# A change to a kernel

A Trainium2 kernel in raw Bass for eight cores. Each change is traced through the code before it is run; then its result is given, and at the end why.

## The inputs

From the reference program:

~~~python
kernel_name = 'mk_sandwich_d1_jaxref_1024_fbf93a'
def setup_inputs(seed: int = 0):
    np.random.seed(seed)
    _w = jnp.asarray
    def _L0_attn_setup():
        import jax, jax.numpy as jnp
        import numpy as np
        SHIFTS = (-32, -16, -4, -1, 1, 4, 16, 32)
        LN_EPS = 1e-05
        key = jax.random.key(seed)
        k_x, k_g, k_v, k_gm, k_bt = jax.random.split(key, 5)
        B, L, D = (4, 4096, 1024)
        n = len(SHIFTS) + 1
        scale = 1.0 / np.sqrt(D)
        x = jax.random.normal(k_x, (B, L, D), dtype=jnp.float32)
        gate_W = jax.random.normal(k_g, (n * D, D), dtype=jnp.float32) * scale
        value_W = jax.random.normal(k_v, (D, D), dtype=jnp.float32) * scale
        gamma = jnp.ones((D,), dtype=jnp.float32)
        beta = jnp.zeros((D,), dtype=jnp.float32)
        return {'x': x, 'gate_W': gate_W, 'value_W': value_W, 'gamma': gamma, 'beta': beta}
    _L0_attn_in = _L0_attn_setup()
    def _L0_ffn_setup():
        import jax, jax.numpy as jnp
        import numpy as np
        B, S, D_MODEL, D_HIDDEN = (4, 2048, 1024, 4096)
        def act_quant(x):
            scale = 127.0 / jnp.clip(jnp.max(jnp.abs(x), axis=-1, keepdims=True), 1e-05)
            return jnp.clip(jnp.round(x * scale), -128, 127) / scale
        def weight_quant(w):
            scale = 1.0 / jnp.clip(jnp.mean(jnp.abs(w)), 1e-05)
            return jnp.clip(jnp.round(w * scale), -1, 1) / scale
        def bit_linear(x, w):
            xq = x + jax.lax.stop_gradient(act_quant(x) - x)
            wq = w + jax.lax.stop_gradient(weight_quant(w) - w)
            return jnp.einsum('bsd,hd->bsh', xq, wq)
        def depthwise_conv1d(x_bcl, w, b):
            y = jax.lax.conv_general_dilated(x_bcl, w, window_strides=(1,), padding=[(1, 1)], dimension_numbers=('NCH', 'OIH', 'NCH'), feature_group_count=x_bcl.shape[1])
            return y + b[None, :, None]
        key = jax.random.key(seed)
        ks = jax.random.split(key, 5)
        lim1 = 1.0 / np.sqrt(D_MODEL)
        lim2 = 1.0 / np.sqrt(D_HIDDEN)
        limc = 1.0 / np.sqrt(3.0)
        return {'x': jax.random.normal(ks[0], (B, S, D_MODEL), dtype=jnp.float32), 'w1': jax.random.uniform(ks[1], (D_HIDDEN, D_MODEL), jnp.float32, -lim1, lim1), 'conv_w': jax.random.uniform(ks[2], (D_HIDDEN, 1, 3), jnp.float32, -limc, limc), 'conv_b': jax.random.uniform(ks[3], (D_HIDDEN,), jnp.float32, -limc, limc), 'w2': jax.random.uniform(ks[4], (D_MODEL, D_HIDDEN), jnp.float32, -lim2, lim2)}
    _L0_ffn_in = _L0_ffn_setup()
    _d = {
        "L0_attn_x": _L0_attn_in["x"],
        "L0_attn_gate_W": _L0_attn_in["gate_W"],
        "L0_attn_value_W": _L0_attn_in["value_W"],
        "L0_attn_gamma": _L0_attn_in["gamma"],
        "L0_attn_beta": _L0_attn_in["beta"],
        "L0_ffn_w1": _L0_ffn_in["w1"],
        "L0_ffn_conv_w": _L0_ffn_in["conv_w"],
        "L0_ffn_conv_b": _L0_ffn_in["conv_b"],
        "L0_ffn_w2": _L0_ffn_in["w2"],
    }
    _x0 = _d["L0_attn_x"]
    _d["L0_attn_x"] = jax.random.normal(jax.random.fold_in(jax.random.key(seed), 1), (4, 8192, 1024), dtype=_x0.dtype)
    del _x0
    return _d
~~~

## The kernel

This version passes the check below. Parts that the changes do not touch are left out, as marked.

~~~python
import contextlib
import numpy as np
import ml_dtypes
import concourse.bass as bass
import concourse.mybir as mybir
from concourse.bass_utils import run_bass_kernel_spmd
F32 = mybir.dt.float32
BF16 = mybir.dt.bfloat16
I16 = mybir.dt.int16
U16 = mybir.dt.uint16
F8 = mybir.dt.float8e4
ALU = mybir.AluOpType
AF = mybir.ActivationFunctionType
AX = mybir.AxisListType
B, SEQ, D = 4, 8192, 1024
DC = D // 128
H = 4096
HC = H // 128
NJ = 9
SHIFTS = [0, -32, -16, -4, -1, 1, 4, 16, 32]
LN_EPS = 1e-5
MAGIC = 1.5 * 2.0 ** 23
CT = 4096
NT = CT // 128
XR = CT + 128
HALO = NT
KR = CT + 16
V_ORDER = [HALO] + list(range(NT))
NV = len(V_ORDER)
NSTART = 10
GROUPS = [list(range(8)) + [HALO]] + [list(range(8 * g, 8 * g + 8)) for g in range(1, 4)]
V_POS = [list(range(NSTART))] + [[8 * g + 2 + i for i in range(8) if 8 * g + 2 + i < NV] for g in range(1, 4)]
NU = 10 * len(GROUPS)
STEPS = []
USTART = []
V_STEP = {}
G_STEP = {}
G_NUM = []
_q0 = 0
for _g, _tiles in enumerate(GROUPS):
    USTART.append(len(STEPS))
    for _k in V_POS[_g]:
        V_STEP[_k] = len(STEPS)
# ... lines 44 to 46 left out
        for _i, _t in enumerate(_tiles):
# ... lines 48 to 51 left out
NS = len(STEPS)
USTART.append(NS)
TP_BEFORE = {0: [0, 1, 2]}
for _k in range(3, NSTART):
    TP_BEFORE[_k - 2] = [_k]
for _g in range(1, 4):
    for _i, _k in enumerate(V_POS[_g]):
        _s = G_STEP[_g - 1, NJ - 1, _i + 2] if _i < 6 else USTART[10 * _g] + _i - 6
        TP_BEFORE.setdefault(_s, []).append(_k)
P_NUM = {}
T_NUM = {}
VR_NUM = {}
VR_USER = []
_p = 0
for _s in range(NS):
    for _k in TP_BEFORE.get(_s, ()):
        T_NUM[_k] = _p
        _p += 1
        if _k >= NSTART:
            VR_NUM["t", _k] = len(VR_USER)
            VR_USER.append(("t", _k))
    P_NUM[_s] = _p
    _p += 1
    if STEPS[_s][0] == "g":
        VR_NUM["g", _s] = len(VR_USER)
        VR_USER.append(("g", _s))
NPS = _p
P_OFF = (2 - NPS) % 4
def bank(p):
    return 2 * ((p + P_OFF) % 4)
def steps_done(s):
    return P_NUM[s - 1] + 1
def tiles_done(k):
    return T_NUM[k] + 1
NG = len(G_NUM)
NQ = NV
CHAIN_TILE = [t for tiles in GROUPS for t in tiles]
HQ = CHAIN_TILE.index(HALO)
HP, HN = 98, D // 4
CHAIN_OF = {t: q for q, t in enumerate(CHAIN_TILE)}
ADDS = []
for _s in G_NUM:
    ADDS.append((ADDS[-1] if ADDS else 0) + (1 if STEPS[_s][2] else 0))
NACC = 17
SPACE = 7
LAST = [max(n for n in range(NG) if STEPS[G_NUM[n]][5] == q) for q in range(NQ)]
CSTART = [G_STEP[STEPS[G_NUM[n]][1], NJ - 1, 0] + 2 + SPACE * STEPS[G_NUM[n]][3] for n in LAST]
CHAIN_AT = {c: q for q, c in enumerate(CSTART)}
C_SQ_A, C_D1, C_D2, C_SQ_B, C_RES, C_OUT, C_SQ, C_MAX, C_X3, C_K3, C_KOUT = 2, 4, 6, 9, 12, 14, 15, 17, 21, 23, 25
LN_AT = {}
for _g in range(1, 4):
    for _i, _k in enumerate(V_POS[_g]):
        LN_AT[USTART[10 * (_g - 1)] + (12 if _g == 1 else 6) + 8 * _i] = _k
NW = 64
NWF = 4
ABS_AT = {92 + 3 * c // 2: c for c in range(NW)}
T_TOT = max(ABS_AT) + 4
QUANT_AT = {T_TOT + 7 + 7 * c // 4: c for c in range(NW)}
T_QEND = max(QUANT_AT)
F0 = NS
PER = [384] * 10 + [256]
NP = len(PER)
PT0 = [384 * p for p in range(NP)]
NTT = [n // 128 for n in PER]
LAG = 2
W1T = HC * NP
FT = HC * (NP + LAG)
TAIL = 12
def y_done(p, tt):
    return HC * (p + LAG) + (HC * tt + HC - 1) // NTT[p]
Y_TILES = [(p, tt) for p in range(NP) for tt in range(NTT[p])]
Y_AT = {y_done(p, tt): y for y, (p, tt) in enumerate(Y_TILES)}
def build_program():
    nc = bass.Bass("TRN2", target_bir_lowering=False)
    stack = contextlib.ExitStack()
    x_d = nc.dram_tensor("x_tm", [XR, D], F32, kind="ExternalInput").ap()
    gate_d = nc.dram_tensor("gate_prep", [NJ, 128, DC, D], F32, kind="ExternalInput").ap()
    value_d = nc.dram_tensor("value_prep", [128, DC, D], F32, kind="ExternalInput").ap()
    w1_d = nc.dram_tensor("w1_prep", [HC, 128, D], F32, kind="ExternalInput").ap()
    w2_d = nc.dram_tensor("w2_prep", [HC, 128, D], F32, kind="ExternalInput").ap()
    convw_d = nc.dram_tensor("conv_prep", [128, 3 * HC], F32, kind="ExternalInput").ap()
    convb_d = nc.dram_tensor("convb_prep", [128, HC], F32, kind="ExternalInput").ap()
    gamma_d = nc.dram_tensor("gamma_prep", [128, D], F32, kind="ExternalInput").ap()
    beta_d = nc.dram_tensor("beta_prep", [128, D], F32, kind="ExternalInput").ap()
    identf_d = nc.dram_tensor("identf", [128, 128], F32, kind="ExternalInput").ap()
    identb_d = nc.dram_tensor("identb", [128, 128], BF16, kind="ExternalInput").ap()
    onesf_d = nc.dram_tensor("onesf", [128, 128], F32, kind="ExternalInput").ap()
    mask_d = nc.dram_tensor("mask", [2, 1], F32, kind="ExternalInput").ap()
    out_d = nc.dram_tensor("out_tm", [CT, D], F32, kind="ExternalOutput").ap()
    v_d = nc.dram_tensor("v_dram", [XR, D], BF16, kind="Internal").ap()
    x1_d = nc.dram_tensor("x1_dram", [NT, 128, D], BF16, kind="Internal").ap()
    vw_d = nc.dram_tensor("vw_dram", [128, DC, D], BF16, kind="Internal").ap()
    gw_d = nc.dram_tensor("gw_dram", [NJ, 128, DC, D], BF16, kind="Internal").ap()
    x2_d = nc.dram_tensor("x2_dram", [CT, D], F32, kind="Internal").ap()
    k3_d = nc.dram_tensor("k3_dram", [KR, D], BF16, kind="Internal").ap()
    m1_d = nc.dram_tensor("m1_dram", [128, HC, D // 2], BF16, kind="Internal").ap()
    m2_d = nc.dram_tensor("m2_dram", [128, HC, D // 2], BF16, kind="Internal").ap()
    top = [17408]
    def alloc(name, shape, dtype, at=None):
        off = top[0] if at is None else at
        t = nc.alloc_sbuf_tensor_at(name, shape, dtype, offset=off)
        end = off + ((int(np.prod(shape[1:])) * mybir.dt.size(dtype) + 31) & ~31)
        if at is None:
            top[0] = end
        return t, off
    identf, _ = alloc("identf_s", [128, 128], F32)
    identb, _ = alloc("identb_s", [128, 128], BF16)
    onesf, _ = alloc("onesf_s", [128, 128], F32)
    convw, _ = alloc("convw_s", [128, 3 * HC], F32)
    cw, _ = alloc("cw_s", [128, 3 * HC], F32)
    convb, _ = alloc("convb_s", [128, HC], F32)
    mask, _ = alloc("mask_s", [2, 1], F32)
    exps, _ = alloc("exps_s", [128, 12], F32)
    nhalf, half, mone, magic = (exps[:, 3 * i:3 * i + 3] for i in range(4))
    st6, _ = alloc("st6", [128, 4, 12], F32)
    mv_v, _ = alloc("mv_v", [128, NV, 2], F32)
    mv_y, _ = alloc("mv_y", [128, NT, 2], F32)
# ... lines 169 to 172 left out
    hmx, _ = alloc("hmx", [128, NP, 3], F32)
    hM, _ = alloc("hM", [128, NP, 3], F32)
    hR, _ = alloc("hR", [128, NP, 3], F32)
    hS, _ = alloc("hS", [128, NP, 3], F32)
    c2, _ = alloc("c2", [128, NP, 3], F32)
    wpart, _ = alloc("wpart", [128, NW], F32)
    wsum, _ = alloc("wsum", [128, 2], F32)
    wtot, _ = alloc("wtot", [128, 2], F32)
    wmean, _ = alloc("wmean", [128, 2], F32)
    ws, _ = alloc("ws", [128, 2], F32)
    wq2, _ = alloc("wq2", [128, 1], F32)
    gamma, _ = alloc("gamma_s", [128, D], F32)
    beta, _ = alloc("beta_s", [128, D], F32)
    wf, wf_off = alloc("wf", [128, NWF, D], F32)
    gate_t, gate_off = alloc("gate_t", [128, 2, DC, D], BF16)
    x1T, x1_off = alloc("x1T", [128, 9, DC, 128], BF16)
    wq8, _ = alloc("wq8", [128, 4, D], F8)
    xv, xv_off = alloc("xv", [128, D], F32)
    x1b, _ = alloc("x1b", [128, D], BF16)
    hx, _ = alloc("hx", [128, DC, 2], BF16)
    acc, acc_off = alloc("acc", [128, NACC, D], F32)
    acch, _ = alloc("acch", [128, HN], F32, at=top[0])
    top[0] += 2304
    vr, vr_off = alloc("vr", [128, 6, D], BF16)
    gr, _ = alloc("gr", [128, 3, D], BF16)
    pr, _ = alloc("pr", [128, 3, D], BF16)
    xt, _ = alloc("xt", [128, 2, D], F32)
    sq, _ = alloc("sq", [128, D], F32)
    kb, _ = alloc("kb", [128, 2, D], BF16)
    mfin, _ = alloc("mfin", [128, 384], BF16)
    diag, _ = alloc("diag", [128, 3, 128], F32)
    junk, _ = alloc("junk", [128, D], BF16)
    assert top[0] <= 229376, top[0]
    m1_t, _ = alloc("m1_t", [128, HC, D], F8, at=wf_off)
    m2_t, _ = alloc("m2_t", [128, HC, D], F8, at=gate_off + 16384)
# ... lines 208 to 212 left out
    yt, _ = alloc("yt", [128, 2, D], F32, at=acc_off + 14 * 4096)
    cv, _ = alloc("cv", [128, 4, 384], F32, at=xv_off)
    abt, _ = alloc("abt", [128, 4, 384], U16, at=x1_off + 8 * 2048)
    mt, _ = alloc("mt", [128, 4, 384], BF16, at=x1_off + 8 * 2048 + 3072)
    ps = nc.alloc_psum_tensor("ps", [128, 8, 512], F32)
    def semaphore(n):
        return stack.enter_context(nc.semaphore(n))
    def semaphores(n, k):
        return [semaphore(f"{n}{i}") for i in range(k)]
    s_const, s_idb, s_kpad, s_m2l, s_xv, s_x1s, s_gmb = (semaphore(n) for n in ("const", "idb", "kpad", "m2l", "xv", "x1s", "gmb"))
    s_hmv, s_hsu = (semaphore(n) for n in ("hmv", "hsu"))
    s_val, s_xld, s_vst = semaphores("val", 4), semaphores("xld", 6), semaphores("vst", 3)
    s_vld, s_gld, s_gst, s_gsw = semaphores("vld", 6), semaphores("gld", 2), semaphores("gst", 2), semaphores("gsw", 2)
    s_wld, s_wst, s_xt = semaphores("wld", NWF), semaphores("wst", 4), semaphores("xt", 2)
    s_x2st, s_kst, s_m1l, s_k3w = semaphores("x2st", NACC), semaphores("kst", 2), semaphores("m1l", 2), semaphores("k3w", 2)
    s_out = semaphores("outst", 2)
    s_mm, s_wtp, s_w1, s_mtr, s_sbc, s_wmm = (semaphore(n) for n in ("mm", "wtp", "w1", "mtr", "sbc", "wmm"))
    s_ev, s_sqa, s_sqb, s_sqr, s_x3, s_rnd, s_wab, s_wtc, s_wrnd, s_tap, s_silu, s_yev = (
        semaphore(n) for n in ("ev", "sqa", "sqb", "sqr", "x3", "rnd", "wab", "wtc", "wrnd", "tap", "silu", "yev"))
    s_x1b, s_mvv, s_hx, s_bn, s_prod, s_add, s_d1, s_d2, s_p3, s_mx, s_k3 = (
        semaphore(n) for n in ("x1b", "mvv", "hx", "bn", "prod", "add", "d1", "d2", "p3", "mx", "k3"))
    s_wsum, s_wcl, s_wq8, s_st1, s_st2, s_and, s_max, s_fold, s_hmx, s_diag, s_qi, s_qc, s_mvy, s_yad = (
        semaphore(n) for n in ("wsum", "wcl", "wq8", "st1", "st2", "and", "max", "fold", "hmx", "diag", "qi", "qc", "mvy", "yad"))
    s_ini, s_pl, s_rv, s_na, s_nb, s_nc, s_ra, s_rb, s_ab, s_wsc, s_hS, s_yab = (
        semaphore(n) for n in ("ini", "pl", "rv", "na", "nb", "nc", "ra", "rb", "ab", "wsc", "hS", "yab"))
    def v_rows(t):
        return [(16, 0, 48), (CT + 32, 48, 128)] if t == HALO else [(64 + 128 * t, 0, 128)]
    def tile_p(t):
        return 2 if t == HALO else 128
    def token_rows(ap, t, shift):
        if t == HALO:
            return ap[63 + shift:64 + CT + shift + 1:CT + 1, :]
        return ap[64 + 128 * t + shift:192 + 128 * t + shift, :]
    def x1_slot(k):
        return 8 if k == 0 else (k - 1) % 9
    def vr_free(m):
        kind, at = VR_USER[m]
        return (s_mm, tiles_done(at)) if kind == "t" else (s_prod, STEPS[at][6] + 1)
    def vld_done(m):
        return 16 * sum(2 if VR_USER[r][0] == "g" and STEPS[VR_USER[r][1]][4] == HALO else 1 for r in range(m % 6, m + 1, 6))
    def w_chunk(c):
        return w1_d[c] if c < HC else w2_d[c - HC]
    def m_chunk(c):
        return m1_d[:, c, :] if c < HC else m2_d[:, c - HC, :]
    def wld_done(c, second):
        return 16 * (c // NWF + 1 + (NW // NWF if second else 0))
    def vst_done(k):
        n = [0, 0, 0]
        for r in range(k + 1):
            n[V_STEP[r] % 3] += 32 if r == 0 else 16
        return list(enumerate(n))
    def v_needed(t, j):
        if t == HALO:
            return 1 if SHIFTS[j] > 0 else 0
        if SHIFTS[j] == 0:
            return t + 1
        return t + 1 if SHIFTS[j] < 0 or t == NT - 1 else t + 2
    def x2st_done(q):
        return 16 * len([r for r in range(q + 1) if r % NACC == q % NACC and CHAIN_TILE[r] != HALO])
    with nc.Block() as block:
        @block.sync
        def _(E):
            E.dma_start(out=identb[:], in_=identb_d).then_inc(s_idb, 16)
            for o, i in ((identf[:], identf_d), (onesf[:], onesf_d), (convw[:], convw_d),
                         (convb[:], convb_d), (mask[:], mask_d)):
                E.dma_start(out=o, in_=i).then_inc(s_const, 16)
            stored = [-1]
            def load_v(s):
                for k in TP_BEFORE.get(s, ()):
                    if k >= NSTART:
                        m = VR_NUM["t", k]
                        E.wait_ge(*vr_free(m - 6))
                        E.wait_ge(s_x1s, 16 * (k - NSTART + 1))
                        E.dma_start(out=vr[:, m % 6, :], in_=x1_d[V_ORDER[k]]).then_inc(s_vld[m % 6], 16)
                if s < NS and STEPS[s][0] == "g":
                    _, _, j, _, t, _, _ = STEPS[s]
                    m = VR_NUM["g", s]
                    if m >= 6:
                        E.wait_ge(*vr_free(m - 6))
                    k = v_needed(t, j)
                    if k > stored[0]:
                        for slot, value in vst_done(k):
                            E.wait_ge(s_vst[slot], value)
                        stored[0] = k
                    if t == HALO:
                        for r in range(2):
                            row = 63 + SHIFTS[j] + (CT + 1) * r
                            E.dma_start(out=vr[r:r + 97:32, m % 6, 0:HN],
                                        in_=v_d[row:row + 1, :].rearrange("o (g c) -> (o g) c", c=HN)).then_inc(s_vld[m % 6], 16)
                    else:
                        E.dma_start(out=vr[:, m % 6, :], in_=token_rows(v_d, t, SHIFTS[j])).then_inc(s_vld[m % 6], 16)
            for tick in range(5, F0 + FT + TAIL):
# ... lines 305 to 317 left out
                if tick == 30:
# ... lines 319 to 384 left out
        def _(E):
            made = [0]
            def step(instr):
                instr.then_inc(s_pl, 1)
                made[0] += 1
                E.wait_ge(s_pl, made[0])
            def deviation(k):
                E.wait_ge(s_mvv, k + 1)
                step(E.tensor_scalar(cols["t0"][:, k:k + 1], mv_v[:, k, 1:2], LN_EPS, None, ALU.add))
                E.tensor_tensor(cols["rv"][:, k:k + 1], cols["t0"][:, k:k + 1], nhalf[:, 0:1], ALU.pow).then_inc(s_rv, 1)
# ... lines 395 to 399 left out
            E.memset(magic, MAGIC).then_inc(s_ini, 1)
            E.wait_ge(s_ini, 1)
            for k in range(NSTART):
                deviation(k)
                if k == 4:
                    E.dma_start(out=gate_t[:, 1], in_=gate_d[0]).then_inc(s_gsw[1], 16)
            for tick in range(5, F0 + FT + TAIL):
# ... lines 407 to 417 left out
                if q is not None:
                    P = tile_p(CHAIN_TILE[q])
# ... lines 420 to 425 left out
                if q is not None:
                    P = tile_p(CHAIN_TILE[q])
# ... lines 428 to 431 left out
                if q is not None:
                    P = tile_p(CHAIN_TILE[q])
# ... lines 434 to 436 left out
                if q is not None:
                    P = tile_p(CHAIN_TILE[q])
# ... lines 439 to 443 left out
                if q is not None:
                    P = tile_p(CHAIN_TILE[q])
# ... lines 446 to 448 left out
                if q is not None:
                    P = tile_p(CHAIN_TILE[q])
# ... lines 451 to 454 left out
                if q is not None:
                    P = tile_p(CHAIN_TILE[q])
# ... lines 457 to 466 left out
                if tick == T_TOT + 1:
                    E.wait_ge(s_wtc, 1)
# ... lines 469 to 494 left out
        def _(E):
            sets = [0]
            freed = {}
            def stats(src, P):
                s = sets[0]
                if s - 4 in freed:
                    E.wait_ge(*freed[s - 4])
                E.bn_stats(st6[0:P, s % 4, 0:6], src(0))
                E.bn_stats(st6[0:P, s % 4, 6:12], src(1)).then_inc(s_bn, 1)
                sets[0] += 1
                return s
            def aggr(s, out, P, sem, count):
                E.wait_ge(s_bn, s + 1)
                E.bn_aggr(out, st6[0:P, s % 4, :]).then_inc(sem, 1)
                freed[s] = (sem, count)
            def make_x1b(k, out, x):
                E.wait_ge(s_rv, k + 1)
                E.tensor_scalar(out, x, mv_v[:, k, 0:1], cols["rv"][:, k:k + 1], ALU.subtract, ALU.mult).then_inc(s_x1b, 1)
            def start_x1b(k):
                if k >= 3:
                    E.wait_ge(s_mm, tiles_done(k - 3))
                make_x1b(k, pr[:, k % 3, :], acc[:, k % 6, :])
            for k in range(NSTART):
                E.wait_ge(s_xld[k % 6], 16 * (k // 6 + 1) + (16 if k % 6 == 0 else 0))
                s = stats(lambda h: acc[:, k % 6, 512 * h:512 * h + 512], 128)
# ... lines 520 to 522 left out
                if k == 4:
# ... lines 524 to 529 left out
            for tick in range(F0 + FT + TAIL):
                f = tick - F0
                if tick < NS and STEPS[tick][0] == "g":
                    _, _, j, _, t, q, n = STEPS[tick]
                    P = tile_p(t)
                    m = VR_NUM["g", tick]
                    E.wait_ge(s_ev, steps_done(tick + 1))
                    E.wait_ge(s_vld[m % 6], vld_done(m))
                    if t == HALO:
                        if j and n >= 3:
                            E.wait_ge(s_add, ADDS[n - 3])
                        E.tensor_tensor(pr[0:HP, n % 3, 0:HN] if j else acch[0:HP, :], gr[0:HP, tick % 3, 0:HN], vr[0:HP, m % 6, 0:HN],
                                        ALU.mult).then_inc(s_prod, 1)
                    elif j == 0:
# ... lines 544 to 546 left out
                        E.tensor_tensor(acc[0:P, q % NACC, :], gr[0:P, tick % 3, :], vr[0:P, m % 6, :], ALU.mult).then_inc(s_prod, 1)
                    else:
# ... lines 549 to 552 left out
                        E.tensor_tensor(pr[0:P, n % 3, :], gr[0:P, tick % 3, :], vr[0:P, m % 6, :], ALU.mult).then_inc(s_prod, 1)
# ... lines 554 to 558 left out
                if 1 <= tick <= NS and STEPS[tick - 1][0] == "g" and STEPS[tick - 1][2]:
                    _, _, _, _, t, q, m = STEPS[tick - 1]
                    P = tile_p(t)
# ... lines 562 to 593 left out
                if q is not None:
                    P = tile_p(CHAIN_TILE[q])
# ... lines 596 to 601 left out
                if q is not None:
                    P = tile_p(CHAIN_TILE[q])
# ... lines 604 to 608 left out
                if q is not None:
                    P = tile_p(CHAIN_TILE[q])
# ... lines 611 to 615 left out
                if q is not None:
                    P = tile_p(CHAIN_TILE[q])
# ... lines 618 to 620 left out
                if q is not None:
                    P = tile_p(CHAIN_TILE[q])
# ... lines 623 to 632 left out
                c = QUANT_AT.get(tick - 2)
                if c is not None:
                    E.wait_ge(s_wrnd, c + 1)
                    E.tensor_scalar(wf[:, c % NWF, :], wf[:, c % NWF, :], MAGIC + 1, MAGIC - 1, ALU.min, ALU.max).then_inc(s_wcl, 1)
                c = QUANT_AT.get(tick - 3)
                if c is not None:
                    E.wait_ge(s_wcl, c + 1)
                    if c >= 4:
                        E.wait_ge(s_wst[c % 4], 16 * (c // 4))
                    E.tensor_scalar(wq8[:, c % 4, :], wf[:, c % NWF, :], MAGIC, None, ALU.subtract, saturate=False).then_inc(s_wq8, 1)
# ... lines 643 to 718 left out
        def _(E):
            junked = []
            def store_v(s):
                k = STEPS[s][1]
                E.wait_ge(s_ev, steps_done(s + 1))
                for r, lo, hi in v_rows(V_ORDER[k]):
                    E.dma_start(out=v_d[r:r + hi - lo, :], in_=gr[lo:hi, s % 3, :]).then_inc(s_vst[s % 3], 16)
            def load_x(k):
                if k < NSTART:
                    s = k % 6
                    if k >= 6:
                        E.wait_ge(s_x1b, k - 5)
                    for r, lo, hi in v_rows(V_ORDER[k]):
                        E.dma_start(out=acc[lo:hi, s, :], in_=x_d[r:r + hi - lo, :]).then_inc(s_xld[s], 16)
            for k in range(4):
                load_x(k)
            E.wait_ge(s_ini, 1)
            E.activation(junk[:, 0:1], exps[:, 0:1], AF.Sigmoid)
            for tick in range(F0 + FT + TAIL):
                f = tick - F0
                if tick == T_TOT:
                    E.wait_ge(s_wtp, 1)
                    u = bank(P_NUM[tick])
                    E.copy(wtot[:], ps[:, u, 0:2]).then_inc(s_wtc, 1)
                for k in TP_BEFORE.get(tick, ()):
# ... lines 744 to 748 left out
                    load_x(k + 4)
                if tick < NS:
# ... lines 751 to 753 left out
                    if s >= 3:
                        if STEPS[s - 3][0] == "v":
                            E.wait_ge(s_vst[s % 3], vst_done(STEPS[s - 3][1])[s % 3][1])
                        else:
                            E.wait_ge(s_prod, STEPS[s - 3][6] + 1)
                    if STEPS[s][0] == "v":
                        E.activation(gr[:, s % 3, :], ps[:, u:u + 2, :], AF.Copy).then_inc(s_ev, 1)
                    else:
                        if STEPS[s][4] == HALO:
                            E.activation(gr[0:HP, s % 3, 0:HN], ps[0:HP, u, 0:HN], AF.Sigmoid).then_inc(s_ev, 1)
                        else:
                            E.activation(gr[:, s % 3, :], ps[:, u:u + 2, :], AF.Sigmoid).then_inc(s_ev, 1)
                if 1 <= tick <= NS and STEPS[tick - 1][0] == "v":
                    store_v(tick - 1)
                for u in range(10):
                    if tick == USTART[u] + 3:
# ... lines 770 to 813 left out
                c = QUANT_AT.get(tick - 5)
# ... lines 815 to 818 left out
                if q is not None:
                    P = tile_p(CHAIN_TILE[q])
# ... lines 821 to 827 left out
                if q is not None:
                    P = tile_p(CHAIN_TILE[q])
# ... lines 830 to 841 left out
                if q is not None:
                    P = tile_p(CHAIN_TILE[q])
# ... lines 844 to 849 left out
                if q is not None:
                    P = tile_p(CHAIN_TILE[q])
# ... lines 852 to 884 left out
        def _(E):
            for s in range(NS):
                for k in TP_BEFORE.get(s, ()):
# ... lines 888 to 892 left out
                    if k < NSTART:
                        E.wait_ge(s_x1b, k + 1)
                        row = pr[:, k % 3, :]
                    else:
                        m = VR_NUM["t", k]
                        E.wait_ge(s_vld[m % 6], vld_done(m))
                        row = vr[:, m % 6, :]
                    tp = ps[:, bank(p), :].bitcast(BF16)
                    for kc in range(DC):
                        mm = E.transpose(tp[:, 128 * kc:128 * kc + 128], row[:, 128 * kc:128 * kc + 128], identb[:])
                    mm.then_inc(s_mm, 1)
                u = bank(P_NUM[s])
# ... lines 905 to 912 left out
                if s == T_TOT:
                    E.wait_ge(s_const, 16 * 5)
                    E.wait_ge(s_wsum, 1)
                    E.matmul(ps[:, u, 0:2], onesf[:], wsum[:], start=True, stop=True).then_inc(s_wtp, 1)
                    E.wait_ge(s_wtc, 1)
                if STEPS[s][0] == "v":
                    k = STEPS[s][1]
                    E.wait_ge(s_ev, tiles_done(k))
# ... lines 921 to 1006 left out
        identb=np.eye(128).astype(ml_dtypes.bfloat16),
        onesf=np.ones((128, 128), dtype=np.float32))
    in_maps = []
    for core in range(8):
        b, half = core >> 1, core & 1
# ... lines 1012 to 1030 left out
        b, half = core >> 1, core & 1
# ... lines 1032 to 1034 left out
~~~

## The check

Each version is built for the chip and then run in the instruction-level simulator with its race detector on. The run must end, and the outputs must be finite and agree with the reference within bounds. A version can fail by a data race, a semaphore race, a deadlock, NaN or inf, wrong values, a read of memory that it has not written, or a refusal by the build. The simulator fills memory that was never written with NaN and refuses most reads of bytes that still belong to an earlier tile. The race detector takes semaphore waits and drains, with what follows from them, as order. Queue order serves between TensorE's matmuls and transposes, except in the row-tile case below; on another engine it does not order a compute instruction's write after an earlier compute instruction's read, whatever the distance. It also counts as data races, when nothing orders them, two engines on one PSUM bank and 32-partition quadrant, reads included; two matmuls from different row tiles of one tiling mode into one bank and quadrant; and two Pool instructions in which different Q7 cores both read or both write the same 16 partitions, the cores being counted from each operand's start partition. A wait on an engine's compute instruction covers its earlier compute instructions. Most reads of SBUF or PSUM bytes last written under another tensor's name are refused, padding included.

## Change 1, to the kernel above

~~~diff
--- before.py
+++ after.py
@@ -51,38 +51,6 @@
     _q0 += len(_tiles)
 NS = len(STEPS)
 USTART.append(NS)
-TP_BEFORE = {0: [0, 1, 2]}
-for _k in range(3, NSTART):
-    TP_BEFORE[_k - 2] = [_k]
-for _g in range(1, 4):
-    for _i, _k in enumerate(V_POS[_g]):
-        _s = G_STEP[_g - 1, NJ - 1, _i + 2] if _i < 6 else USTART[10 * _g] + _i - 6
-        TP_BEFORE.setdefault(_s, []).append(_k)
-P_NUM = {}
-T_NUM = {}
-VR_NUM = {}
-VR_USER = []
-_p = 0
-for _s in range(NS):
-    for _k in TP_BEFORE.get(_s, ()):
-        T_NUM[_k] = _p
-        _p += 1
-        if _k >= NSTART:
-            VR_NUM["t", _k] = len(VR_USER)
-            VR_USER.append(("t", _k))
-    P_NUM[_s] = _p
-    _p += 1
-    if STEPS[_s][0] == "g":
-        VR_NUM["g", _s] = len(VR_USER)
-        VR_USER.append(("g", _s))
-NPS = _p
-P_OFF = (2 - NPS) % 4
-def bank(p):
-    return 2 * ((p + P_OFF) % 4)
-def steps_done(s):
-    return P_NUM[s - 1] + 1
-def tiles_done(k):
-    return T_NUM[k] + 1
 NG = len(G_NUM)
 NQ = NV
 CHAIN_TILE = [t for tiles in GROUPS for t in tiles]
@@ -106,8 +74,37 @@
 NWF = 4
 ABS_AT = {92 + 3 * c // 2: c for c in range(NW)}
 T_TOT = max(ABS_AT) + 4
-QUANT_AT = {T_TOT + 7 + 7 * c // 4: c for c in range(NW)}
+W_STEP = T_TOT + 4
+QUANT_AT = {W_STEP + 5 + 7 * c // 4: c for c in range(NW)}
 T_QEND = max(QUANT_AT)
+TP_BEFORE = {0: [0, 1, 2]}
+for _k in range(3, NSTART):
+    TP_BEFORE[_k - 2] = [_k]
+T_NUM = {}
+P_NUM = []
+_p = 0
+for _s in range(NS):
+    for _k in TP_BEFORE.get(_s, ()):
+        T_NUM[_k] = _p
+        _p += 1
+    if _s == W_STEP:
+        W_NUM = _p
+        _p += 1
+    P_NUM.append(_p)
+    _p += 1
+NPS = _p
+def steps_done(s):
+    return P_NUM[s - 1] + 1
+def tiles_done(k):
+    return T_NUM[k] + 1
+def bank(p):
+    return 2 * ((p + 2 - NPS) % 4)
+IN_PLACE = [k for g, tiles in enumerate(GROUPS) for k in V_POS[g] if V_ORDER[k] != HALO and V_ORDER[k] in tiles]
+GR_USER = [s for s in range(NS) if STEPS[s][0] == "g" or STEPS[s][1] not in IN_PLACE]
+GR_NUM = {s: m for m, s in enumerate(GR_USER)}
+IN_PLACE_TILES = [V_ORDER[k] for k in IN_PLACE]
+VR_USER = [s for s in G_NUM if STEPS[s][2] or STEPS[s][4] not in IN_PLACE_TILES]
+VR_NUM = {s: m for m, s in enumerate(VR_USER)}
 F0 = NS
 PER = [384] * 10 + [256]
 NP = len(PER)
@@ -161,8 +158,8 @@
     cw, _ = alloc("cw_s", [128, 3 * HC], F32)
     convb, _ = alloc("convb_s", [128, HC], F32)
     mask, _ = alloc("mask_s", [2, 1], F32)
-    exps, _ = alloc("exps_s", [128, 12], F32)
-    nhalf, half, mone, magic = (exps[:, 3 * i:3 * i + 3] for i in range(4))
+    exps, _ = alloc("exps_s", [128, 15], F32)
+    nhalf, half, mone, magic, nmagic = (exps[:, 3 * i:3 * i + 3] for i in range(5))
     st6, _ = alloc("st6", [128, 4, 12], F32)
     mv_v, _ = alloc("mv_v", [128, NV, 2], F32)
     mv_y, _ = alloc("mv_y", [128, NT, 2], F32)
@@ -191,6 +188,7 @@
     x1b, _ = alloc("x1b", [128, D], BF16)
     hx, _ = alloc("hx", [128, DC, 2], BF16)
     acc, acc_off = alloc("acc", [128, NACC, D], F32)
+    accv, _ = alloc("accv", [128, NACC, 2 * D], BF16, at=acc_off)
     acch, _ = alloc("acch", [128, HN], F32, at=top[0])
     top[0] += 2304
     vr, vr_off = alloc("vr", [128, 6, D], BF16)
@@ -221,18 +219,18 @@
         return [semaphore(f"{n}{i}") for i in range(k)]
     s_const, s_idb, s_kpad, s_m2l, s_xv, s_x1s, s_gmb = (semaphore(n) for n in ("const", "idb", "kpad", "m2l", "xv", "x1s", "gmb"))
     s_hmv, s_hsu = (semaphore(n) for n in ("hmv", "hsu"))
-    s_val, s_xld, s_vst = semaphores("val", 4), semaphores("xld", 6), semaphores("vst", 3)
+    s_val, s_xld, s_x1t, s_vst = semaphores("val", 4), semaphores("xld", NSTART), semaphores("x1t", 9), semaphores("vst", 10)
     s_vld, s_gld, s_gst, s_gsw = semaphores("vld", 6), semaphores("gld", 2), semaphores("gst", 2), semaphores("gsw", 2)
     s_wld, s_wst, s_xt = semaphores("wld", NWF), semaphores("wst", 4), semaphores("xt", 2)
     s_x2st, s_kst, s_m1l, s_k3w = semaphores("x2st", NACC), semaphores("kst", 2), semaphores("m1l", 2), semaphores("k3w", 2)
     s_out = semaphores("outst", 2)
-    s_mm, s_wtp, s_w1, s_mtr, s_sbc, s_wmm = (semaphore(n) for n in ("mm", "wtp", "w1", "mtr", "sbc", "wmm"))
-    s_ev, s_sqa, s_sqb, s_sqr, s_x3, s_rnd, s_wab, s_wtc, s_wrnd, s_tap, s_silu, s_yev = (
-        semaphore(n) for n in ("ev", "sqa", "sqb", "sqr", "x3", "rnd", "wab", "wtc", "wrnd", "tap", "silu", "yev"))
+    s_mm, s_w1, s_mtr, s_sbc, s_wmm = (semaphore(n) for n in ("mm", "w1", "mtr", "sbc", "wmm"))
+    s_ev, s_sqa, s_sqb, s_sqr, s_x3, s_rnd, s_wab, s_wrnd, s_tap, s_silu, s_yev = (
+        semaphore(n) for n in ("ev", "sqa", "sqb", "sqr", "x3", "rnd", "wab", "wrnd", "tap", "silu", "yev"))
     s_x1b, s_mvv, s_hx, s_bn, s_prod, s_add, s_d1, s_d2, s_p3, s_mx, s_k3 = (
         semaphore(n) for n in ("x1b", "mvv", "hx", "bn", "prod", "add", "d1", "d2", "p3", "mx", "k3"))
-    s_wsum, s_wcl, s_wq8, s_st1, s_st2, s_and, s_max, s_fold, s_hmx, s_diag, s_qi, s_qc, s_mvy, s_yad = (
-        semaphore(n) for n in ("wsum", "wcl", "wq8", "st1", "st2", "and", "max", "fold", "hmx", "diag", "qi", "qc", "mvy", "yad"))
+    s_wsum, s_wq8, s_st1, s_st2, s_and, s_max, s_fold, s_hmx, s_diag, s_qi, s_qc, s_mvy, s_yad = (
+        semaphore(n) for n in ("wsum", "wq8", "st1", "st2", "and", "max", "fold", "hmx", "diag", "qi", "qc", "mvy", "yad"))
     s_ini, s_pl, s_rv, s_na, s_nb, s_nc, s_ra, s_rb, s_ab, s_wsc, s_hS, s_yab = (
         semaphore(n) for n in ("ini", "pl", "rv", "na", "nb", "nc", "ra", "rb", "ab", "wsc", "hS", "yab"))
     def v_rows(t):
@@ -245,11 +243,10 @@
         return ap[64 + 128 * t + shift:192 + 128 * t + shift, :]
     def x1_slot(k):
         return 8 if k == 0 else (k - 1) % 9
-    def vr_free(m):
-        kind, at = VR_USER[m]
-        return (s_mm, tiles_done(at)) if kind == "t" else (s_prod, STEPS[at][6] + 1)
+    def x1t_done(k):
+        return 16 * len([r for r in range(NSTART, k + 1) if x1_slot(r) == x1_slot(k)])
     def vld_done(m):
-        return 16 * sum(2 if VR_USER[r][0] == "g" and STEPS[VR_USER[r][1]][4] == HALO else 1 for r in range(m % 6, m + 1, 6))
+        return 16 * sum(2 if STEPS[VR_USER[r]][4] == HALO else 1 for r in range(m % 6, m + 1, 6))
     def w_chunk(c):
         return w1_d[c] if c < HC else w2_d[c - HC]
     def m_chunk(c):
@@ -257,10 +254,7 @@
     def wld_done(c, second):
         return 16 * (c // NWF + 1 + (NW // NWF if second else 0))
     def vst_done(k):
-        n = [0, 0, 0]
-        for r in range(k + 1):
-            n[V_STEP[r] % 3] += 32 if r == 0 else 16
-        return list(enumerate(n))
+        return 16 * (k // 10 + 1) + (16 if k % 10 == 0 else 0)
     def v_needed(t, j):
         if t == HALO:
             return 1 if SHIFTS[j] > 0 else 0
@@ -273,26 +267,23 @@
         @block.sync
         def _(E):
             E.dma_start(out=identb[:], in_=identb_d).then_inc(s_idb, 16)
+            for k in range(NSTART):
+                if k == 3:
+                    E.wait_ge(s_val[1], 16)
+                for r, lo, hi in v_rows(V_ORDER[k]):
+                    E.dma_start(out=acc[lo:hi, k, :], in_=x_d[r:r + hi - lo, :]).then_inc(s_xld[k], 16)
             for o, i in ((identf[:], identf_d), (onesf[:], onesf_d), (convw[:], convw_d),
                          (convb[:], convb_d), (mask[:], mask_d)):
                 E.dma_start(out=o, in_=i).then_inc(s_const, 16)
             stored = [-1]
             def load_v(s):
-                for k in TP_BEFORE.get(s, ()):
-                    if k >= NSTART:
-                        m = VR_NUM["t", k]
-                        E.wait_ge(*vr_free(m - 6))
-                        E.wait_ge(s_x1s, 16 * (k - NSTART + 1))
-                        E.dma_start(out=vr[:, m % 6, :], in_=x1_d[V_ORDER[k]]).then_inc(s_vld[m % 6], 16)
-                if s < NS and STEPS[s][0] == "g":
+                if s in VR_NUM:
                     _, _, j, _, t, _, _ = STEPS[s]
-                    m = VR_NUM["g", s]
+                    m = VR_NUM[s]
                     if m >= 6:
-                        E.wait_ge(*vr_free(m - 6))
-                    k = v_needed(t, j)
-                    if k > stored[0]:
-                        for slot, value in vst_done(k):
-                            E.wait_ge(s_vst[slot], value)
+                        E.wait_ge(s_prod, STEPS[VR_USER[m - 6]][6] + 1)
+                    for k in range(stored[0] + 1, v_needed(t, j) + 1):
+                        E.wait_ge(s_vst[k % 10], vst_done(k))
                         stored[0] = k
                     if t == HALO:
                         for r in range(2):
@@ -315,6 +306,12 @@
                     if k > NSTART:
                         E.wait_ge(s_x1b, k)
                     E.dma_start(out=xv[:], in_=token_rows(x_d, V_ORDER[k], 0)).then_inc(s_xv, 16)
+                for g in range(1, 4):
+                    for i, k in enumerate(V_POS[g]):
+                        if tick == G_STEP[g - 1, NJ - 1, i] + 2:
+                            E.wait_ge(s_mm, steps_done(G_STEP[g - 1, NJ - 1, i] + 1))
+                            E.wait_ge(s_x1s, 16 * (k - NSTART + 1))
+                            E.dma_start_transpose(out=x1T[:, x1_slot(k)], in_=x1_d[V_ORDER[k]]).then_inc(s_x1t[x1_slot(k)], 16)
                 if tick == 30:
                     E.dma_start(out=gamma[:], in_=gamma_d).then_inc(s_gmb, 16)
                     E.dma_start(out=beta[:], in_=beta_d).then_inc(s_gmb, 16)
@@ -397,11 +394,12 @@
             E.memset(nhalf, -0.5)
             E.memset(half, 0.5)
             E.memset(mone, -1.0)
+            E.memset(nmagic, -MAGIC)
             E.memset(magic, MAGIC).then_inc(s_ini, 1)
             E.wait_ge(s_ini, 1)
             for k in range(NSTART):
                 deviation(k)
-                if k == 4:
+                if k == 5:
                     E.dma_start(out=gate_t[:, 1], in_=gate_d[0]).then_inc(s_gsw[1], 16)
             for tick in range(5, F0 + FT + TAIL):
                 for u in range(2, 10):
@@ -464,8 +462,8 @@
                         E.tensor_scalar(cols["scm"][0:P, q:q + 1], cols["t5"][0:P, q:q + 1], 1.0 / 127.0, mask[0:2, 0:1], ALU.mult, ALU.mult).then_inc(s_ab, 1)
                     else:
                         E.tensor_scalar(cols["scm"][0:P, q:q + 1], cols["t5"][0:P, q:q + 1], 1.0 / 127.0, None, ALU.mult).then_inc(s_ab, 1)
-                if tick == T_TOT + 1:
-                    E.wait_ge(s_wtc, 1)
+                if tick == W_STEP + 1:
+                    E.wait_ge(s_ev, W_NUM + 1)
                     step(E.tensor_scalar(wmean[:], wtot[:], 1.0 / (H * D), 1e-5, ALU.mult, ALU.max))
                     step(E.tensor_tensor(ws[:], wmean[:], mone[:, 0:2], ALU.pow))
                     step(E.tensor_scalar(wq2[:], wmean[:, 1:2], 1.0 / 127.0, None, ALU.mult))
@@ -513,14 +511,14 @@
             def start_x1b(k):
                 if k >= 3:
                     E.wait_ge(s_mm, tiles_done(k - 3))
-                make_x1b(k, pr[:, k % 3, :], acc[:, k % 6, :])
+                make_x1b(k, pr[:, k % 3, :], acc[:, k, :])
             for k in range(NSTART):
-                E.wait_ge(s_xld[k % 6], 16 * (k // 6 + 1) + (16 if k % 6 == 0 else 0))
-                s = stats(lambda h: acc[:, k % 6, 512 * h:512 * h + 512], 128)
+                E.wait_ge(s_xld[k], 16 * len(v_rows(V_ORDER[k])))
+                s = stats(lambda h: acc[:, k, 512 * h:512 * h + 512], 128)
                 if k:
                     start_x1b(k - 1)
                 aggr(s, mv_v[:, k, :], 128, s_mvv, k + 1)
-                if k == 4:
+                if k == 5:
                     E.wait_ge(s_ev, tiles_done(0))
                     E.tensor_copy(hx[:], x1T[:, 8, :, 47:81:33]).then_inc(s_hx, 1)
             start_x1b(NSTART - 1)
@@ -532,25 +530,32 @@
                 if tick < NS and STEPS[tick][0] == "g":
                     _, _, j, _, t, q, n = STEPS[tick]
                     P = tile_p(t)
-                    m = VR_NUM["g", tick]
                     E.wait_ge(s_ev, steps_done(tick + 1))
-                    E.wait_ge(s_vld[m % 6], vld_done(m))
+                    g3 = GR_NUM[tick] % 3
+                    if tick in VR_NUM:
+                        m = VR_NUM[tick]
+                        E.wait_ge(s_vld[m % 6], vld_done(m))
+                        value = vr[:, m % 6, :]
+                    else:
+                        k = V_ORDER.index(t)
+                        E.wait_ge(s_vst[k % 10], vst_done(k))
+                        value = accv[:, q % NACC, D:2 * D]
                     if t == HALO:
                         if j and n >= 3:
                             E.wait_ge(s_add, ADDS[n - 3])
-                        E.tensor_tensor(pr[0:HP, n % 3, 0:HN] if j else acch[0:HP, :], gr[0:HP, tick % 3, 0:HN], vr[0:HP, m % 6, 0:HN],
+                        E.tensor_tensor(pr[0:HP, n % 3, 0:HN] if j else acch[0:HP, :], gr[0:HP, g3, 0:HN], value[0:HP, 0:HN],
                                         ALU.mult).then_inc(s_prod, 1)
                     elif j == 0:
                         if q >= NACC:
                             E.wait_ge(s_x2st[q % NACC], x2st_done(q - NACC))
                             E.wait_ge(s_k3, q - NACC + 1)
-                        E.tensor_tensor(acc[0:P, q % NACC, :], gr[0:P, tick % 3, :], vr[0:P, m % 6, :], ALU.mult).then_inc(s_prod, 1)
+                        E.tensor_tensor(acc[0:P, q % NACC, :], gr[0:P, g3, :], value[0:P, :], ALU.mult).then_inc(s_prod, 1)
                     else:
                         if n >= 3:
                             E.wait_ge(s_add, ADDS[n - 3])
                         if j == 1 and t == 0:
                             E.wait_ge(s_mm, tiles_done(NSTART - 1))
-                        E.tensor_tensor(pr[0:P, n % 3, :], gr[0:P, tick % 3, :], vr[0:P, m % 6, :], ALU.mult).then_inc(s_prod, 1)
+                        E.tensor_tensor(pr[0:P, n % 3, :], gr[0:P, g3, :], value[0:P, :], ALU.mult).then_inc(s_prod, 1)
                 if 0 <= f < W1T:
                     hc, n = f % HC, PER[f // HC]
                     E.wait_ge(s_tap, f + 1)
@@ -630,16 +635,6 @@
                     E.wait_ge(s_wab, NW)
                     E.tensor_reduce(wsum[:, 0:1], wpart[:, 0:HC], AX.X, ALU.add)
                     E.tensor_reduce(wsum[:, 1:2], wpart[:, HC:NW], AX.X, ALU.add).then_inc(s_wsum, 1)
-                c = QUANT_AT.get(tick - 2)
-                if c is not None:
-                    E.wait_ge(s_wrnd, c + 1)
-                    E.tensor_scalar(wf[:, c % NWF, :], wf[:, c % NWF, :], MAGIC + 1, MAGIC - 1, ALU.min, ALU.max).then_inc(s_wcl, 1)
-                c = QUANT_AT.get(tick - 3)
-                if c is not None:
-                    E.wait_ge(s_wcl, c + 1)
-                    if c >= 4:
-                        E.wait_ge(s_wst[c % 4], 16 * (c // 4))
-                    E.tensor_scalar(wq8[:, c % 4, :], wf[:, c % NWF, :], MAGIC, None, ALU.subtract, saturate=False).then_inc(s_wq8, 1)
                 p, r = divmod(f - 7, HC)
                 if f >= 7 and r % 4 == 0 and p < NP:
                     b, n = r // 4, PER[p]
@@ -718,55 +713,57 @@
         @block.scalar
         def _(E):
             junked = []
+            def value_rows(s):
+                k = STEPS[s][1]
+                if k in IN_PLACE:
+                    return accv[:, CHAIN_OF[V_ORDER[k]] % NACC, D:2 * D]
+                return gr[:, GR_NUM[s] % 3, :]
             def store_v(s):
                 k = STEPS[s][1]
                 E.wait_ge(s_ev, steps_done(s + 1))
                 for r, lo, hi in v_rows(V_ORDER[k]):
-                    E.dma_start(out=v_d[r:r + hi - lo, :], in_=gr[lo:hi, s % 3, :]).then_inc(s_vst[s % 3], 16)
-            def load_x(k):
-                if k < NSTART:
-                    s = k % 6
-                    if k >= 6:
-                        E.wait_ge(s_x1b, k - 5)
-                    for r, lo, hi in v_rows(V_ORDER[k]):
-                        E.dma_start(out=acc[lo:hi, s, :], in_=x_d[r:r + hi - lo, :]).then_inc(s_xld[s], 16)
-            for k in range(4):
-                load_x(k)
+                    E.dma_start(out=v_d[r:r + hi - lo, :], in_=value_rows(s)[lo:hi, :]).then_inc(s_vst[k % 10], 16)
             E.wait_ge(s_ini, 1)
-            E.activation(junk[:, 0:1], exps[:, 0:1], AF.Sigmoid)
             for tick in range(F0 + FT + TAIL):
                 f = tick - F0
-                if tick == T_TOT:
-                    E.wait_ge(s_wtp, 1)
-                    u = bank(P_NUM[tick])
-                    E.copy(wtot[:], ps[:, u, 0:2]).then_inc(s_wtc, 1)
                 for k in TP_BEFORE.get(tick, ()):
                     E.wait_ge(s_mm, tiles_done(k))
                     if k == 9:
                         E.wait_ge(s_hx, 1)
                     E.activation(x1T[:, x1_slot(k)], ps[:, bank(T_NUM[k]), :].bitcast(BF16).rearrange("p (c t) -> p c t", t=128),
                                  AF.Copy).then_inc(s_ev, 1)
-                    load_x(k + 4)
+                if tick == W_STEP:
+                    E.wait_ge(s_mm, W_NUM + 1)
+                    E.copy(wtot[:], ps[:, bank(W_NUM), 0:2]).then_inc(s_ev, 1)
                 if tick < NS:
                     s = tick
                     u = bank(P_NUM[s])
                     E.wait_ge(s_mm, steps_done(s + 1))
-                    if s >= 3:
-                        if STEPS[s - 3][0] == "v":
-                            E.wait_ge(s_vst[s % 3], vst_done(STEPS[s - 3][1])[s % 3][1])
+                    if s in GR_NUM:
+                        m = GR_NUM[s]
+                        if m >= 3:
+                            before = STEPS[GR_USER[m - 3]]
+                            if before[0] == "v":
+                                E.wait_ge(s_vst[before[1] % 10], vst_done(before[1]))
+                            else:
+                                E.wait_ge(s_prod, before[6] + 1)
+                    else:
+                        q = CHAIN_OF[V_ORDER[STEPS[s][1]]]
+                        if q >= NACC:
+                            if CHAIN_TILE[q - NACC] != HALO:
+                                E.wait_ge(s_x2st[q % NACC], x2st_done(q - NACC))
+                            E.wait_ge(s_k3, q - NACC + 1)
+                    if STEPS[s][0] == "v":
+                        E.activation(value_rows(s), ps[:, u:u + 2, :], AF.Copy).then_inc(s_ev, 1)
+                    else:
+                        if STEPS[s][4] == HALO:
+                            E.activation(gr[0:HP, GR_NUM[s] % 3, 0:HN], ps[0:HP, u, 0:HN], AF.Sigmoid).then_inc(s_ev, 1)
                         else:
-                            E.wait_ge(s_prod, STEPS[s - 3][6] + 1)
-                    if STEPS[s][0] == "v":
-                        E.activation(gr[:, s % 3, :], ps[:, u:u + 2, :], AF.Copy).then_inc(s_ev, 1)
-                    else:
-                        if STEPS[s][4] == HALO:
-                            E.activation(gr[0:HP, s % 3, 0:HN], ps[0:HP, u, 0:HN], AF.Sigmoid).then_inc(s_ev, 1)
-                        else:
-                            E.activation(gr[:, s % 3, :], ps[:, u:u + 2, :], AF.Sigmoid).then_inc(s_ev, 1)
+                            E.activation(gr[:, GR_NUM[s] % 3, :], ps[:, u:u + 2, :], AF.Sigmoid).then_inc(s_ev, 1)
                 if 1 <= tick <= NS and STEPS[tick - 1][0] == "v":
                     store_v(tick - 1)
                 for u in range(10):
-                    if tick == USTART[u] + 3:
+                    if tick == USTART[u] + (3 if u else 7):
                         if u:
                             E.wait_ge(s_gsw[u % 2], 16 * ((u + 1) // 2))
                         else:
@@ -811,7 +808,11 @@
                         E.wait_ge(s_wsc, 1)
                     E.wait_ge(s_wld[c % NWF], wld_done(c, True))
                     E.activation(wf[:, c % NWF, :], wf[:, c % NWF, :], AF.Identity, bias=magic[:, 0:1], scale=ws[:, c // HC:c // HC + 1]).then_inc(s_wrnd, 1)
-                c = QUANT_AT.get(tick - 5)
+                    if c >= 4:
+                        E.wait_ge(s_wst[c % 4], 16 * (c // 4))
+                    E.wait_ge(s_wrnd, c + 1)
+                    E.activation(wq8[:, c % 4, :], wf[:, c % NWF, :], AF.Sign, bias=nmagic[:, 0:1], saturate=False).then_inc(s_wq8, 1)
+                c = QUANT_AT.get(tick - 1)
                 if c is not None:
                     E.wait_ge(s_wq8, c + 1)
                     E.dma_start(out=m_chunk(c), in_=wq8[:, c % 4, :].bitcast(BF16)).then_inc(s_wst[c % 4], 16)
@@ -890,17 +891,16 @@
                         E.wait_ge(s_idb, 16)
                     if p >= 4:
                         E.wait_ge(s_ev, p - 3)
-                    if k < NSTART:
-                        E.wait_ge(s_x1b, k + 1)
-                        row = pr[:, k % 3, :]
-                    else:
-                        m = VR_NUM["t", k]
-                        E.wait_ge(s_vld[m % 6], vld_done(m))
-                        row = vr[:, m % 6, :]
+                    E.wait_ge(s_x1b, k + 1)
                     tp = ps[:, bank(p), :].bitcast(BF16)
                     for kc in range(DC):
-                        mm = E.transpose(tp[:, 128 * kc:128 * kc + 128], row[:, 128 * kc:128 * kc + 128], identb[:])
+                        mm = E.transpose(tp[:, 128 * kc:128 * kc + 128], pr[:, k % 3, 128 * kc:128 * kc + 128], identb[:])
                     mm.then_inc(s_mm, 1)
+                if s == W_STEP:
+                    E.wait_ge(s_ev, W_NUM - 3)
+                    E.wait_ge(s_const, 16 * 5)
+                    E.wait_ge(s_wsum, 1)
+                    E.matmul(ps[:, bank(W_NUM), 0:2], onesf[:], wsum[:], start=True, stop=True).then_inc(s_mm, 1)
                 u = bank(P_NUM[s])
                 if P_NUM[s] >= 4:
                     E.wait_ge(s_ev, P_NUM[s] - 3)
@@ -910,14 +910,12 @@
                         E.wait_ge(s_gld[unit % 2], 16 * ((unit - 10) // 2 + 1))
                     elif unit:
                         E.wait_ge(s_gsw[unit % 2], 16 * ((unit + 1) // 2))
-                if s == T_TOT:
-                    E.wait_ge(s_const, 16 * 5)
-                    E.wait_ge(s_wsum, 1)
-                    E.matmul(ps[:, u, 0:2], onesf[:], wsum[:], start=True, stop=True).then_inc(s_wtp, 1)
-                    E.wait_ge(s_wtc, 1)
                 if STEPS[s][0] == "v":
                     k = STEPS[s][1]
-                    E.wait_ge(s_ev, tiles_done(k))
+                    if k < NSTART:
+                        E.wait_ge(s_ev, tiles_done(k))
+                    else:
+                        E.wait_ge(s_x1t[x1_slot(k)], x1t_done(k))
                     for kc in range(DC):
                         if s == 0 and kc % 2 == 0:
                             E.wait_ge(s_val[kc // 2], 16)
~~~

### Trace

1. The hunks in order:
 - The numbering tables are rewritten. `TP_BEFORE` now covers only k < 10, the weight-total matmul gets its own number `W_NUM` at `W_STEP`, `VR_NUM` is rewritten, and `GR_NUM` and `IN_PLACE` are new.
 - `exps` grows to 15 columns with `nmagic`.
 - `accv` aliases `acc` as BF16.
 - Semaphores: `xld` has 10, `vst` has 10, `x1t` has 9; `wtp`, `wtc` and `wcl` go.
 - SP now loads x into `acc[:, k, :]`, and `load_v` covers only `VR_NUM` steps.
 - SP adds DMA transposes into `x1T` for k >= 10.
 - Pool: `nmagic` memset, a later gate load, a wait on `s_ev`.
 - DVE: x from slot k, values from `vr` or `accv`, clamp and subtract removed.
 - ACT: V goes to `accv` or `gr`, Sign makes `wq8`, the x loads are removed.
 - PE: no transposes for k >= 10, a W matmul, a wait on `s_x1t`.

2. Numbers and banks. `bank(p)` is the old formula. The PE matmul waits `s_ev >= W_NUM-3` and increments `s_mm`. ACT at tick `W_STEP` waits `s_mm >= W_NUM+1`, copies and increments `s_ev`; only then does it evict step 194, whose number is `W_NUM+1`. ABS_AT ends at 186, so T_TOT is 190 and W_STEP 194, with no transpose beside it. Pool waits `s_ev >= W_NUM+1` before reading `wtot`. Both counters stay one per number.

3. Which tiles are in place? V_ORDER[k] is tile k-1. Group 0 gives k=1..8 (tiles 0..7), group 1 gives k=10..16 (tiles 9..15), then 17..23 and 25..31. HALO and tiles 8, 16, 24 keep `gr` and `vr`. HALO is therefore always in `VR_NUM`, so `value[0:HP, 0:HN]` is a `vr` slot.

4. Does V overwrite x still needed? V step k writes the upper 2048 bytes of slot k-1, where x of number k-1 sat. PE waits `s_ev >= tiles_done(k)`, whose transpose waited `s_x1b >= k+1`. DVE's stats and x1b of k-1 come earlier than x1b k, so the wait covers them, and ACT waits on PE's `s_mm`. Ordered.

5. Names and overlap. ACT writes `accv[:, q, D:2*D]`; the store DMA and the DVE product both read it as `accv`. The j=0 product then writes all 4096 bytes as `acc`, so later reads of `acc` find that name. The product overlaps its own input: element i writes bytes 4i..4i+3 and reads 2048+2i. A write at i hits values 2i-1024 and 2i-1023, both at most i for i <= 1023, so ascending order is safe. The Trainium skill says `tensor_tensor` never uses the split two-port mode, and FP32 output keeps it at one element per cycle. The store still reads those bytes, but `E.wait_ge(s_vst[k % 10], vst_done(k))` stands before the product.

6. Slot reuse by ACT. Tile 17 has q=18, slot 1, with earlier chain 1. ACT waits `s_x2st` and `s_k3 >= 2`, the waits DVE used for that slot. Can that wait hang? USTART[10] is 91 and USTART[20] is 171. Group 0's chains start at 82+2+7i; chain 7 reaches C_K3 at 82+51+23 = 156, before V step 171. Group 1's j=8 starts at 163; chain 15 (i=6) reaches C_K3 at 163+44+23 = 230, before step 251. Every wait looks back. q=25 follows HALO, but is tile 24, not in place.

7. `vst` counts. Slot 0: k=0 gives 32, k=10 gives 48, k=20 gives 64; `vst_done` returns 32, 48, 64. Slot 1: 16, 32, 48, 64 (k=1, 11, 21, 31). Could store 11 land before store 1 is known complete? ACT reaches it only after gate steps that waited `s_prod` of group 0 products, and DVE's j=0 product for tile 0 waited on store 1. For k=9 the `gr` reuse wait does this. No increment can be mistaken for another.

8. `gr` and `vr`. GR_NUM puts k=0 at 0 and k=9 at 1, gates from 2. The m=3 user waits `s_vst[0] >= 32`, the m=4 user `s_vst[9] >= 16`, and a user whose slot a gate step held waits on that step's product. `vr` slots wait on the product of user m-6, and `vld_done` counts two for HALO. `load_v` waits each k separately up to v_needed, at most 32.

9. DMA transposes. For g=1, i=0, k=10 goes to slot 0, held by tile 0 (k=1). SP waits `s_mm` past gate step 82, tile 0's last use. k=17 goes to slot 7 after step 89. For g=2, slots (8+i)%9 match tiles 8+i; for g=3, (7+i)%9 match tiles 16+i. PE waits `x1t_done`: slot 0 gives 16, 32, 48 for k=10, 19, 28. The source wait `s_x1s >= 16*(k-9)` precedes it. LN_AT ends at 68, 153 and at most 233, ahead of j=8 at 82, 163, 243. The rules allow it: issued from SP, BF16, SBUF destination, 128 partitions. The Trainium skill warns of two transposing streams; no second one is printed, and left-out code cannot be judged. Whether the builder maps [128, 1024] onto [128, 8, 128] as c = 128*kc + p is not printed.

10. Can SP stall before those transposes? At group 1, `load_v` next needs step 99 (tile 8, stored k=9) and then step 107. The lookahead line is left out; one of ordinary length at tick 91 stays short of anything needing k=17.

11. Start. SP waits `s_val[1]` before loading k=3; its issuer is left out, and value weights need a casting DMA, which only Pool issues. DVE at k=5 does hx after `s_ev >= 1`; tile 0 needs only x1b 0, issued at k=1. ACT's k=9 eviction waits `s_hx`, before which DVE waited only on tiles 0 and 1. No cycle appears. `s_xld` expects 32 for HALO and 16 otherwise, matching the DMAs.

12. Quantization. Identity gives w*ws+MAGIC, an integer; Sign with bias -MAGIC gives -1, 0 or 1, equal to the clip. ACT waits its own `s_wrnd >= c+1`, and `s_wst` for the old `wq8` store, which was issued at QUANT_AT[c-4]+1, earlier in its stream. `nmagic` is written before `s_ini`, which ACT waits on. `saturate=False` on `activation` is a new argument there; the printed lines show it only on `tensor_scalar`.

13. Space. 12 FP32 columns pad from 48 to 64 bytes and 15 take 60, also 64: no growth. Semaphores total about 141 of the 256 on the core, of which some are reserved.

14. Weighing: no race, miscount or cycle was found. The riskiest access is the in-place product over `accv`, closed by the `s_vst` wait. What remains open is the transpose's shape and the `saturate` argument. The forecast is a pass.

Verdict before the run: it passes the check (chance of passing: 79 in 100).

### Result

The version read memory that it had not written, or went out of bounds.

~~~text
RuntimeError: Attempt to read data for sbuf tensor vr_104 (id: 67) accessed memory that's partially uninitialized
~~~

## Trying a fix

The message reports a read of `vr` that finds part of it never written. In group 0, tiles 0 to 7 are now in place, so their j = 0 steps are absent from `VR_USER`, and the first user, m = 0, is HALO at j = 0. Its two DMAs fill only partitions 0, 32, 64, 96 and 1, 33, 65, 97 of slot 0, while DVE reads `value[0:HP, 0:HN]`, 98 partitions. Before the change, eight full tile loads came first and left all six slots written. The new `VR_USER` line removed them. Later HALO users m = 9j take slots 3 or 0, already filled by full loads. A repair can write slot 0's 98 by 256 block before the HALO DMAs; a Pool memset keeps in-place values and the single product.

~~~diff
--- before.py
+++ after.py
@@ -396,4 +396,5 @@
             E.memset(mone, -1.0)
             E.memset(nmagic, -MAGIC)
+            E.memset(vr[0:HP, 0, 0:HN], 0.0)
             E.memset(magic, MAGIC).then_inc(s_ini, 1)
             E.wait_ge(s_ini, 1)
~~~

The memset precedes Pool's `s_ini` increment. ACT waits on `s_ini` before storing V number 0, and SP waits on that store's `s_vst[0] >= 32` before the HALO DMAs, whose `s_vld` DVE awaits. Write, overwrite and read are thus ordered without a new count or any space. The run stopped early, so later parts may hide faults: the DMA transpose's layout into `x1T`, `Sign` with `saturate`, and left-out code. These keep a pass likely but not certain. Chance of passing: 75 in 100.

The patched version passed the check.

The run confirms that defining slot 0's 98 by 256 block clears the read, and that the transpose's layout and `saturate` on `Sign` pass as written; the patched version was not run on a chip. The patch clears the reported read and gives up no part of the change and no printed overlap. For the chip it seems only to quiet the check: the rows it defines carry no halo data, and whether anything later uses them rests on left-out lines. It adds no wait. DVE could do the memset instead, ahead of its first `s_x1b` increment, on which V step 0 depends.

## Why change 1 failed

The rule is the check's: a DVE product such as this one may not read unwritten memory, whether or not the result uses it. Full loads, made for other steps, had met it by accident. The halo load still overwrites the rows that carry data. Stale tile rows in the others passed before and zeros pass now, so their values appear unused; on a chip the garbage should be harmless (not run).

The trace in hindsight. Step 3 reached the place and closed it too early: "HALO is therefore always in `VR_NUM`, so `value[0:HP, 0:HN]` is a `vr` slot." That settles which buffer is read, but not who wrote its 98 partitions. Step 8 then checked only waits and counts: "`vld_done` counts two for HALO". Two completed DMAs were taken for a full operand.

Step 3 had itself found tiles 0 to 7 in place. Running `VR_NUM` for its first trip would have shown that HALO had no earlier user in its slot.

Step 7 lists slot 0 of `s_vst` only to k = 20; k = 30 brings it to 80, which `vst_done` also returns. The two points that step 14 left open, the DMA transpose's shape and `saturate` on `activation`, also stand in the patched version, so neither fails this check.

To carry over. When a change drops users from a rotating buffer, renumber the first users and check that a partial load read at full width does not now land in a slot that no earlier user has filled.
